# A change to a kernel

A Trainium2 kernel in raw Bass. Each change is traced through the code before it is run; then its result is given, and at the end why.

## The inputs

From the reference program:

~~~python
kernel_name = 'mk_sandwich_d1_jaxref_r4_2120cc'
_drawn_inputs = setup_inputs
def setup_inputs(seed: int=0):
    np.random.seed(seed)
    _w = jnp.asarray
    def _L0_attn_setup():
        import jax, jax.numpy as jnp
        import numpy as np
        DIM = 512
        HIDDEN = 1024
        BATCH = 4
        SEQ = 512
        key = jax.random.key(seed)
        ks = jax.random.split(key, 4)
        scale_in = 1.0 / np.sqrt(DIM)
        scale_out = 1.0 / np.sqrt(HIDDEN)
        return {'x': jax.random.normal(ks[0], (BATCH, SEQ, DIM), dtype=jnp.float32), 'W_in': jax.random.normal(ks[1], (HIDDEN, DIM), dtype=jnp.float32) * scale_in, 'b_in': jnp.zeros((HIDDEN,), dtype=jnp.float32), 'W_out': jax.random.normal(ks[2], (DIM, HIDDEN), dtype=jnp.float32) * scale_out, 'b_out': jnp.zeros((DIM,), dtype=jnp.float32), 'gamma': jnp.ones((HIDDEN,), dtype=jnp.float32), 'beta': jnp.zeros((HIDDEN,), dtype=jnp.float32)}
    _L0_attn_in = _L0_attn_setup()
    def _L0_ffn_setup():
        import jax, jax.numpy as jnp
        import numpy as np
        B, S, H, I = (1, 64, 512, 1536)
        def _quantized_matmul(x, w, scale):
            wq = w.astype(jnp.float8_e4m3fn).astype(x.dtype)
            y = jnp.einsum('bsi,io->bso', x, wq)
            return y * scale
        key = jax.random.key(seed)
        ks = jax.random.split(key, 7)
        return {'x': jax.random.normal(ks[0], (B, S, H), dtype=jnp.float32), 'gate_w': jax.random.normal(ks[1], (H, I), dtype=jnp.float32) * 0.02, 'up_w': jax.random.normal(ks[2], (H, I), dtype=jnp.float32) * 0.02, 'down_w': jax.random.normal(ks[3], (I, H), dtype=jnp.float32) * 0.02, 'gate_scale': jax.random.uniform(ks[4], (I,), dtype=jnp.float32, minval=0.5, maxval=1.5), 'up_scale': jax.random.uniform(ks[5], (I,), dtype=jnp.float32, minval=0.5, maxval=1.5), 'down_scale': jax.random.uniform(ks[6], (H,), dtype=jnp.float32, minval=0.5, maxval=1.5)}
    _L0_ffn_in = _L0_ffn_setup()
    _d = {'L0_attn_x': _L0_attn_in['x'], 'L0_attn_W_in': _L0_attn_in['W_in'], 'L0_attn_b_in': _L0_attn_in['b_in'], 'L0_attn_W_out': _L0_attn_in['W_out'], 'L0_attn_b_out': _L0_attn_in['b_out'], 'L0_attn_gamma': _L0_attn_in['gamma'], 'L0_attn_beta': _L0_attn_in['beta'], 'L0_ffn_gate_w': _L0_ffn_in['gate_w'], 'L0_ffn_up_w': _L0_ffn_in['up_w'], 'L0_ffn_down_w': _L0_ffn_in['down_w'], 'L0_ffn_gate_scale': _L0_ffn_in['gate_scale'], 'L0_ffn_up_scale': _L0_ffn_in['up_scale'], 'L0_ffn_down_scale': _L0_ffn_in['down_scale']}
    _x0 = _d['L0_attn_x']
    _d['L0_attn_x'] = jax.random.normal(jax.random.fold_in(jax.random.key(seed), 1), (2, 1024, 512), dtype=_x0.dtype)
    del _x0
    return _d
def setup_inputs(seed=0):
    import zlib
    import numpy as np
    out = dict(_drawn_inputs(seed))
    spreads = {'L0_attn_b_in': (0.0, 0.1),
     'L0_attn_b_out': (0.0, 0.1),
     'L0_attn_gamma': (1.0, 0.2),
     'L0_attn_beta': (0.0, 0.1)}
    factors = {}
    for name, (base, spread) in spreads.items():
        noise = np.random.default_rng([zlib.crc32(name.encode()), seed]).standard_normal(out[name].shape)
        drawn = base * np.exp(spread * noise) if base else spread * noise
        out[name] = jnp.asarray(drawn.astype(out[name].dtype))
    for name, factor in factors.items():
        out[name] = (out[name] * factor).astype(out[name].dtype)
    return out
~~~

## The kernel

This version passes the check below. Parts that the changes do not touch are left out, as marked.

~~~python
from contextlib import ExitStack
from dataclasses import dataclass, field
import concourse.bass as bass
from concourse import mybir
P = 128
F32 = mybir.dt.float32
F32R = mybir.dt.float32r
I32 = mybir.dt.int32
ALU = mybir.AluOpType
ACT = mybir.ActivationFunctionType
AX_X = mybir.AxisListType.X
LN_EPS = 1e-5
# ... lines 13 to 41 left out
class Timetable:
    def __init__(self, last_step):
        self.jobs = {}
        self.last_step = last_step
        self.tensor_before = None
    def add(self, engine, name, steps, after, rank, two_ports=False, no_ports=False):
        self.jobs[name] = Job(engine, steps, list(after), rank, two_ports, no_ports)
    def tensor(self, name, steps, after, rank=0.0):
        after = list(after)
        if self.tensor_before is not None:
            after.append((self.tensor_before, 0.0))
        self.tensor_before = name
        self.add("tensor", name, steps, after, rank)
    def lay(self):
        open_jobs = {e: [] for e in ENGINE_FREE}
        for name, job in self.jobs.items():
# ... lines 58 to 66 left out
        free = dict(ENGINE_FREE)
        shared_until, pool_until = -60.0, -60.0
        tick = -600
        while len(begin) < len(self.jobs) or running:
# ... lines 71 to 79 left out
            for engine, names in open_jobs.items():
# ... lines 81 to 96 left out
                if engine == "gpsimd" and job.steps > 1 and not job.no_ports and any(
                        self.jobs[v].two_ports and self.jobs[v].ready <= now and self.jobs[v].rank < job.rank
                        for v in open_jobs["vector"]):
# ... lines 100 to 106 stand in the diff
                if engine == "vector" and job.two_ports:
# ... lines 108 to 111 left out
U_STEPS, Y_STEPS, TRANSPOSE_STEPS, GATE_UP_STEPS, DOWN_STEPS, FIRST_U_STEPS, ROUND_STEPS = 7.0, 14.0, 1.0, 3.9, 1.9, 7.4, 2.8
ROOT_STEPS, NORM_STEPS, RESIDUAL_STEPS, LOW_STEPS = 1.7, 2.8, 2.8, 1.6
SIDE_STEPS = 0.95
BEHIND_TENSOR, BEHIND_SIDE, BEHIND_POOL = 1.0, 0.3, 0.5
ISSUE_STEPS, LOAD_STEPS, LOAD_LANDS = 1.0, 1.5, 7.0
# ... lines 117 to 138 stand in the diff
    TH = T // batch
    def side(engine, name, after, rank, steps=SIDE_STEPS, two_ports=False):
        t.add(engine, name, steps, after, rank, two_ports)
    def rank(n, k):
        return 100.0 * n + k
    def pair(*name):
        return [(*name, h) for h in range(2)]
    def norm_x(n, after, k):
        for b in range(batch):
            for h in range(2):
                side("vector", ("x_half", n, b, h), after, k)
            side("vector", ("x_whole", n, b), [(v, 0.0) for v in pair("x_half", n, b)], k)
# ... lines 151 to 170 stand in the diff
        side("vector", ("y_whole", n, b), [(v, 0.0) for v in pair("y_half", n, b)], k)
        side("gpsimd", ("y_root", n, b), [(("y_whole", n, b), 0.2)], k, ROOT_STEPS)
# ... lines 173 to 179 stand in the diff
                side("vector", ("residual", n, b, h), [(("y_norm", n, b, h), 0.2)], k, two_ports=True)
# ... lines 181 to 187 left out
    def transpose_x1(n, b, after, k):
        t.tensor(("t2", n, b), TRANSPOSE_STEPS, [(v, 0.2) for v in pair("r_norm", n, b)] + after, k)
        for h in range(2):
# ... lines 191 to 209 stand in the diff
        if n < LAST:
            side("gpsimd", ("z_norm", n, b), [(("z_root", n, b), 0.0)], k, NORM_STEPS)
            done = [("z_norm", n, b)]
        else:
            for h in range(2):
                side("vector", ("z_norm", n, b, h), [(("z_root", n, b), BEHIND_POOL)], k, two_ports=True)
            done = pair("z_norm", n, b)
        if n < LAST or b < batch - 1:
            side("gpsimd", ("z_add", n, b), [(v, 0.2) for v in done], k, RESIDUAL_STEPS)
        else:
            for h in range(2):
                side("vector", ("z_add", n, b, h), [(v, 0.2) for v in done], k)
    def load(name, after, parts=1):
        t.add("sync", name, ISSUE_STEPS * parts, after, 0.0)
# ... lines 224 to 235 stand in the diff
    def weights():
        before = {}
        def behind(strand, name):
            after = [(before[strand], 0.0)] if strand in before else []
            before[strand] = name
            return after
        for i in range(NP):
# ... lines 243 to 250 left out
            if by_transfer(i):
# ... lines 252 to 257 left out
                t.add("gpsimd", ("settle", i), SETTLE_ISSUE_STEPS,
# ... lines 259 to 264 stand in the diff
                j = bank_before(i)
# ... lines 266 to 271 left out
            for h in range(2):
                side("vector", ("peak", i, h), done(i) + behind("peak", ("peak", i, h)) + [(peaks_from, 0.0)], PEAK_RANK + 0.01 * i)
# ... lines 274 to 279 stand in the diff
    for j in range(KH):
# ... lines 281 to 284 left out
        for jj in range(4):
            side("scalar", ("first_u_copy", q, jj), [(("first_u", q), BEHIND_TENSOR)], 0)
    norm_x(1, x_landed[1], -2)
    for b in range(batch):
# ... lines 289 to 295 stand in the diff
        x_landed[n] = load(("x_load", n), [(("t1", n - 1, b), X_BEHIND if n < 4 else 0.3) for b in range(batch)], parts=batch)
        norm_x(n, x_landed[n], rank(n - 1, 10) if n > 2 else X2)
# ... lines 298 to 358 stand in the diff
        down(LAST, i, rank(NB, 9))
# ... lines 360 to 366 left out
def recurrent_sandwich_kernel(nc, x, w_in_t, w_out_t, b_in, beta, gamma, b_out, gate_w, up_w, down_w,
                              gate_scale, up_scale, down_scale, identity, out):
    batch, seq, dim = x.shape
    hidden = w_in_t.shape[1]
    inner = gate_w.shape[1]
    KD = dim // P
    KH = hidden // P
    KI = inner // P
    T = 128
    NB = seq // T
    LAST = NB - 1
    CH = KH * batch
    RING = 2 * T
    TOK = batch * T
    HALF = dim // 2
    TH = T // batch
    QUADS = KH // 4
    MS = KH // 2
# ... lines 385 to 387 left out
    with ExitStack() as ctx:
        def sb(name, shape, dt=F32):
            return ctx.enter_context(nc.sbuf_tensor(name, shape, dt))
        def ps(name, shape):
            return ctx.enter_context(nc.psum_tensor(name, shape, F32))
        def sem(name):
            return ctx.enter_context(nc.semaphore(name))
        w_in_sb = sb("w_in_sb", [P, KD, hidden])
# ... lines 396 to 402 left out
        cols = sb("cols", [P, 3, KH])
# ... lines 404 to 408 left out
        pieces = []
# ... lines 410 to 417 left out
        NP = len(pieces)
# ... lines 419 to 421 left out
        x_norm_t = sb("x_norm_t", [P, KD, TOK])
        pairs = sb("pairs", [P, RING, CH, 2])
        pairs_by_batch = pairs[:, :, :, :].rearrange("p s (b j) k -> p s b j k", b=batch)
        x_res = [sb(f"x_res{i}", [P, batch, dim]) for i in range(2)]
        y = sb("y", [P, batch, dim])
# ... lines 427 to 433 stand in the diff
        fused_lo = sb("fused_lo", [P, NF, TOK], F32R)
        z = sb("z", [P, batch, dim])
        OWN = 3
        raw_own = sb("raw_own", [P, OWN, dim])
        raw = [raw_own[:, r, :] for r in range(OWN)] + [z[:, b, :] for b in range(batch)] + [
            x_res[1][:, b, :] for b in range(batch)] + [x1_norm[:, b, :] for b in range(batch)]
        EARLY_RAW, LATE_RAW, EARLY = len(raw), len(raw) - 2 * batch, GATE_UP_PIECES
        raw_of = [i % EARLY_RAW if i < EARLY else (i - EARLY) % LATE_RAW for i in range(NP)]
        raw_use = [raw_of[:i].count(raw_of[i]) for i in range(NP)]
        def raw_before(i):
            return max((j for j in range(i) if raw_of[j] == raw_of[i]), default=None)
        NR = 4
        rounders_own = sb("rounders", [P, NR, dim], F32R)
        rounders = [rounders_own[:, r, :] for r in range(NR)] + [
            x1_lo[:, b * KD // 2:(b + 1) * KD // 2, :].rearrange("p k t -> p (k t)") for b in range(batch)]
        rounder_of = [i % len(rounders) if i < EARLY else (i - EARLY) % NR for i in range(NP)]
# ... lines 450 to 455 left out
        norms = sb("norms", [P, 10, batch])
# ... lines 457 to 470 stand in the diff
            return max((j for j in bank_of if j < i and bank_of[j] == bank_of[i]), default=None)
# ... lines 472 to 474 left out
        s_w_in_in = [sem(f"s_w_in_in{m}") for m in range(MS)]
        s_w_out_in = sem("s_w_out_in")
        s_ident_in = sem("s_ident_in")
        s_raw_in = [sem(f"s_raw_in{r}") for r in range(EARLY_RAW)]
# ... lines 479 to 483 left out
        s_cleared = sem("s_cleared")
        s_bias = sem("s_bias")
# ... lines 486 to 488 left out
        s_peak = sem("s_peak")
# ... lines 490 to 495 stand in the diff
        s_blank = sem("s_blank")
# ... lines 497 to 504 left out
        s_x_norm_t = sem("s_x_norm_t")
# ... lines 506 to 513 stand in the diff
        s_x1 = sem("s_x1")
# ... lines 515 to 520 left out
        s_fused = sem("s_fused")
# ... lines 522 to 541 left out
        def z_normed(tile):
# ... lines 543 to 562 stand in the diff
            return max(i for i in range(EARLY) if raw_of[i] == r)
        def last_in_rounder(r):
            return max(i for i in range(NP) if rounder_of[i] == r)
        def last_rounded_in(bank):
            return tensor_pieces(max(i for i in bank_of if bank_of[i] == bank) + 1)
        at = timetable(NB, T, batch, KH, KI, NP, raw_before, bank_before, rounder_before, PEAKS_FROM)
# ... lines 569 to 577 left out
        def _(eng):
# ... lines 579 to 603 left out
            def load_late():
# ... lines 605 to 609 left out
                for j in range(KH):
# ... lines 611 to 617 stand in the diff
                if n >= 2:
                    eng.wait_ge(s_out_ready, batch * (n - 1))
                for b in range(batch):
                    eng.dma_start(x_res[n % 2][b:P:batch, :, :], x_blocks[n][b]).then_inc(s_x_res_in, 16)
# ... lines 622 to 640 left out
        def _(eng):
# ... lines 642 to 647 left out
            def transpose_x():
                for n in range(NB):
# ... lines 650 to 661 stand in the diff
                            ins = eng.transpose(bank[:, k * P:(k + 1) * P], x_in[:, b, k * P:(k + 1) * P],
                                                ident[:, :])
                        ins.then_inc(s_t1, 1)
            def project_first_u():
                for m in range(MS):
                    yield HEAD + FIRST["first_u"][m]
                    if m == 0:
                        eng.wait_ge(s_x_norm_t, 1)
# ... lines 670 to 677 left out
                for quad in range(QUADS):
# ... lines 679 to 681 left out
                    eng.wait_ge(s_first_u, quad + 1)
# ... lines 683 to 688 left out
                    ins.then_inc(s_u_psum, 1)
            def project_u():
# ... lines 691 to 712 stand in the diff
                for n in range(NB):
                    for b in range(batch):
                        for part in range(4):
                            yield at["y", n, b, part]
# ... lines 717 to 725 stand in the diff
                                    eng.wait_ge(s_x1_lo, batch * (LAST - 1) + b + 1)
                            for j in range(2 * part, 2 * part + 2):
                                ins = eng.matmul(wide[b][:, :],
# ... lines 729 to 731 left out
                        ins.then_inc(s_y_psum, 1)
            def transpose_x1():
                for n in range(NB):
                    for b in range(batch):
                        yield at["t2", n, b]
# ... lines 737 to 743 stand in the diff
                            eng.wait_ge(s_y_copied, 2 * (tile + 1))
                        for k in range(KD):
                            ins = eng.transpose(x1_bank(n, b)[:, k * P:(k + 1) * P], x1_norm[:, b, k * P:(k + 1) * P],
                                                ident[:, :])
                        ins.then_inc(s_t2, 1)
            def gate_up_products():
                for p in range(NB):
                    for i in range(KI):
# ... lines 752 to 754 left out
                            eng.wait_ge(s_x1_lo, batch * (p + 1))
# ... lines 756 to 767 stand in the diff
                                    ins = eng.matmul(gate_up[g][:, v, :], w_q[:, k, i * P:(i + 1) * P],
                                                     part[:, k, :], start=(k == 0 and part is x1_hi),
                                                     stop=(k == KD - 1 and part is x1_lo))
                        ins.then_inc(s_gate_up, 1)
            def down_products():
                for p in range(NB):
                    for i in range(KI):
# ... lines 775 to 781 left out
                        for b in range(batch):
# ... lines 783 to 791 left out
                            if i == KI - 1:
                                ins.then_inc(s_z_psum, 1)
                        if i < KI - 1:
                            ins.then_inc(s_down, 1)
            def round_weights():
                for i in bank_of:
# ... lines 798 to 800 left out
                        eng.wait_ge(s_signed_ident, 2)
# ... lines 802 to 809 stand in the diff
                               ).then_inc(s_rounded, 1)
# ... lines 811 to 813 left out
        def _(eng):
            def clear():
# ... lines 816 to 844 stand in the diff
            def whole_stats(w, tile):
# ... lines 846 to 1030 left out
        def _(eng):
            def warm_up():
# ... lines 1033 to 1035 left out
                eng.wait_ge(s_bias, 1)
# ... lines 1037 to 1041 left out
            def copy_x():
                for n in range(NB):
# ... lines 1044 to 1054 stand in the diff
                        ins.then_inc(s_x_norm_t, 1)
            def copy_first_u():
                parts = [(0, m, wide[m], 2) for m in range(MS)] + [(1, quad, wide[quad], 4) for quad in range(QUADS)]
                for part, (g, m, bank, columns) in enumerate(parts):
                    for jj in range(columns):
                        yield HEAD + FIRST["first_u_copy"][m] + jj if g == 0 else at["first_u_copy", m, jj]
                        j = columns * m + jj
                        if jj == 0:
                            eng.wait_ge(s_u_psum, part + 1)
# ... lines 1064 to 1067 left out
                                ACT.Identity, bias=u_bias[:, j:j + 1])
                    ins.then_inc(s_first_u, 1)
# ... lines 1070 to 1088 stand in the diff
                for t in range(NB * T):
# ... lines 1090 to 1097 stand in the diff
                        for h in range(2):
# ... lines 1099 to 1149 left out
        def _(eng):
            def prepare():
                yield HEAD
                eng.memset(minus_half[:, :], -0.5).then_inc(s_minus_half, 1)
                eng.wait_ge(s_minus_half, 1)
# ... lines 1155 to 1192 left out
            def low_parts():
                for p in range(NB):
                    for i in range(KI):
                        yield at["low", p, i]
                        f = i % NF
                        eng.wait_ge(s_fused_hi, KI * p + i + 1)
                        eng.tensor_tensor(fused_lo[:, f, :], fused[:, f, :],
                                          fused_hi[:, f, :].bitcast(F32), ALU.subtract).then_inc(s_fused_lo, 1)
            def add_constants():
                for i in range(NP):
                    if not by_transfer(i):
                        continue
                    yield at["add", i]
                    eng.wait_ge(s_raw_in[raw_of[i]], 16 * (raw_use[i] + 1))
                    eng.wait_ge(s_constant, i + 1)
                    eng.dma_start(raw[raw_of[i]], rounders[rounder_of[i]].bitcast(F32),
                                  accum_op=ALU.add).then_inc(s_summed[raw_of[i]], 16)
            def settle_weights():
                for i in range(NP):
                    if not by_transfer(i):
                        continue
                    yield at["settle", i]
# ... lines 1215 to 1221 stand in the diff
            weave(*strands)
# ... lines 1223 to 1255 left out
~~~

## The check

Each version is built for the chip and then run in the instruction-level simulator with its race detector on. The run must end, and the outputs must be finite and agree with the reference within bounds. A version can fail by a data race, a semaphore race, a deadlock, NaN or inf, wrong values, a read of memory that it has not written, or a refusal by the build. The simulator fills memory that was never written with NaN and refuses most reads of bytes that still belong to an earlier tile. The race detector takes semaphore waits and drains, with what follows from them, as order. Queue order serves between TensorE's matmuls and transposes, except in the row-tile case below; on another engine it does not order a compute instruction's write after an earlier compute instruction's read, whatever the distance. It also counts as data races, when nothing orders them, two engines on one PSUM bank and 32-partition quadrant, reads included; two matmuls from different row tiles of one tiling mode into one bank and quadrant; and two Pool instructions in which different Q7 cores both read or both write the same 16 partitions, the cores being counted from each operand's start partition. A wait on an engine's compute instruction covers its earlier compute instructions. Most reads of SBUF or PSUM bytes last written under another tensor's name are refused, padding included.

## Change 1, to the kernel above

~~~diff
--- before.py
+++ after.py
@@ -100,7 +100,10 @@
                     continue
                 names.remove(name)
                 begin[name] = now
-                free[engine] = now + job.steps
+                steps = job.steps
+                if engine not in ("vector", "scalar") and 0 <= now < self.last_step:
+                    steps *= PACE
+                free[engine] = now + steps
                 running.append((free[engine], name))
                 if engine == "gpsimd" and not job.no_ports:
                     pool_until = free[engine]
@@ -117,22 +120,39 @@
 ADD_ISSUE_STEPS, SETTLE_ISSUE_STEPS, SUM_STEPS, SUM_LANDS = 2.2, 1.9, 3.0, 6.0
 ENGINE_FREE = {"tensor": -4.0, "vector": -18.0, "scalar": -1.5, "gpsimd": -20.0, "sync": -24.0, "dma": -9.5}
 LAG = 3
+NG, NF = 2, 3
+PACE = 1.05
 DOWN_RANK, NEGATE_RANK, ISSUE_RANK, PEAK_RANK, FIRST_X1_RANK = 20.0, 0.0, -2.0, 150.0, -4.0
-Y_AT_CHUNK = (3, 10)
-LATE_Y_AT_CHUNK = {0: (4, 12), 1: (4, 11), 5: (2, 8), 6: (3, 11)}
+FIRST_Y_AT_CHUNK = 4
+BETWEEN = {
+    1: {1: "y023", 8: "y1", 10: "x0 x1", 12: "u0", 14: "u1", 15: "u2 t0 u3 t1 Y001"},
+    2: {1: "y023", 7: "y1", 9: "x0 x1", 10: "u0", 12: "u1", 14: "u2", 15: "u3 t0 t1 Y0"},
+    3: {5: "y1", 7: "x0 x1", 8: "u0", 9: "u1", 11: "u2", 14: "u3", 15: "Y001 t0 t1 Y023"},
+    4: {3: "y101", 4: "y123", 6: "x0 x1", 7: "u0", 8: "u1", 9: "u2", 10: "u3", 14: "Y001", 15: "Y023 t0 t1 Y1"},
+    5: {12: "t0", 13: "t1", 14: "Y001", 15: "Y023"},
+    6: {4: "y1", 12: "t0 t1"},
+}
 GATE_UP_PIECES = 24
 TENSOR_FIRST = 16
 X2 = -1.2
 X_BEHIND = 8.0
-PEAKS_FROM = 60.0
+PEAKS_FROM = 120.0
 WARM_PRODUCTS = 4
+POOL_PIECES = (7, 11, 15, 19, 23)
+ADD_STEPS, LIFT_RANK = 2.7, 0.0
 W_OUT_FROM, W_OUT_EVERY = 8.0, 6.0
 def by_transfer(i):
     return i >= 28 or i in (9, 13, 17, 21)
+def by_pool(i):
+    return i in POOL_PIECES
+def pool_pieces(i):
+    return sum(by_pool(k) for k in range(i))
+def by_tensor(i):
+    return not by_transfer(i) and not by_pool(i)
 def transfer_pieces(i):
     return sum(by_transfer(k) for k in range(i))
 def tensor_pieces(i):
-    return i - transfer_pieces(i)
+    return sum(by_tensor(k) for k in range(i))
 def timetable(NB, T, batch, KH, KI, NP, raw_before, bank_before, rounder_before, peaks_from):
     t = Timetable(NB * T)
     LAST = NB - 1
@@ -151,20 +171,27 @@
             side("gpsimd", ("x_root", n, b), [(("x_whole", n, b), 0.2)], k, ROOT_STEPS)
             side("gpsimd", ("x_norm", n, b), [(("x_root", n, b), 0.0)], k, NORM_STEPS)
     def transpose_x(n, b, k):
-        t.tensor(("t1", n, b), TRANSPOSE_STEPS, [(("x_norm", n, b), 0.2)], k)
+        after = [(v, 0.2) for v in pair("y_copy", n - 2, b)] if n >= 4 else []
+        if n == 3:
+            after = [(("fuse", 0, KI - NG + b), 0.2)]
+        t.tensor(("t1", n, b), TRANSPOSE_STEPS, [(("x_norm", n, b), 0.2)] + after, k)
         for h in range(2):
             side("scalar", ("t1_copy", n, b, h), [(("t1", n, b), 0.5)], k)
     def project_u(n, m, k):
-            after = [((*("t1_copy", n, b), h), 0.2) for b in range(batch) for h in range(2)]
+            g = m // 2
+            after = [(v, 0.2) for v in pair("t1_copy", n, g)]
             if m >= 2:
                 after += [(("u_copy", n, m - 2, q), 0.2) for q in range(4)]
             t.tensor(("u", n, m), U_STEPS, after, k)
+            free = [((n - 2) * T + TH * (g + 1), 1.0)] if n > 1 else []
             for q in range(4):
-                side("scalar", ("u_copy", n, m, q), [(("u", n, m), BEHIND_TENSOR)], k)
-    def project_y(n, b, k):
-        for part in range(4):
+                side("scalar", ("u_copy", n, m, q), [(("u", n, m), BEHIND_TENSOR)] + free, k)
+    def project_y(n, b, k, parts=range(4)):
+        for part in parts:
             t.tensor(("y", n, b, part), Y_STEPS / 4,
                      [(T * n + TH * (b + 1), 0.5)] + (w_out_landed + rows_landed if (n, b) == (0, 0) else []), k)
+        if 3 not in parts:
+            return
         for h in range(2):
             side("vector", ("y_copy", n, b, h), [(("y", n, b, 3), BEHIND_TENSOR)], k)
             side("vector", ("y_half", n, b, h), [(("y_copy", n, b, h), 0.0)], k)
@@ -173,7 +200,8 @@
         for h in range(2):
             side("vector", ("y_norm", n, b, h), [(("y_root", n, b), BEHIND_POOL)], k, two_ports=True)
         if n < LAST or b < batch - 1:
-            side("gpsimd", ("residual", n, b), [(v, 0.2) for v in pair("y_norm", n, b)], k, RESIDUAL_STEPS)
+            side("gpsimd", ("residual", n, b),
+                 [(v, 0.2) for v in pair("y_norm", n, b)] + [(("landed", "x_res", n), LOAD_LANDS)], k, RESIDUAL_STEPS)
             summed = [("residual", n, b)] * 2
         else:
             for h in range(2):
@@ -191,19 +219,19 @@
             side("scalar", ("x1_high", n, b, h), [(("t2", n, b), 0.5)], k)
             side("vector", ("x1_low", n, b, h), [(("t2", n, b), 0.5)] + [(v, 0.4) for v in pair("x1_high", n, b)], k)
     def gate_up(p, i, after, k):
-        if KI * p + i >= 3:
-            after = after + [(("fuse", *divmod(KI * p + i - 3, KI)), 0.1)]
+        if KI * p + i >= NG:
+            after = after + [(("fuse", *divmod(KI * p + i - NG, KI)), 0.1)]
         t.tensor(("gate_up", p, i), GATE_UP_STEPS, after, k)
         side("scalar", ("gate", p, i), [(("gate_up", p, i), BEHIND_TENSOR)], k)
         side("vector", ("fuse", p, i), [(("gate", p, i), BEHIND_SIDE)], k)
-        before = [(("down", *divmod(KI * p + i - 3, KI)), 0.1)] if KI * p + i >= 3 else []
+        before = [(("down", *divmod(KI * p + i - NF, KI)), 0.1)] if KI * p + i >= NF else []
         side("scalar", ("high", p, i), [(("fuse", p, i), BEHIND_SIDE)] + before, k)
         side("gpsimd", ("low", p, i), [(("high", p, i), 0.1)], k, LOW_STEPS)
     def down(p, i, k, after=()):
         t.tensor(("down", p, i), DOWN_STEPS, [(("low", p, i), 0.1), *after], k)
-    def norm_z(n, b, after, k):
+    def norm_z(n, b, after, k, k_copy=None):
         for h in range(2):
-            side("vector", ("z_copy", n, b, h), [(after, BEHIND_TENSOR)], k)
+            side("vector", ("z_copy", n, b, h), [(after, BEHIND_TENSOR)], k if k_copy is None else k_copy)
             side("vector", ("z_half", n, b, h), [(("z_copy", n, b, h), 0.0)], k)
         side("vector", ("z_whole", n, b), [(v, 0.0) for v in pair("z_half", n, b)], k)
         side("gpsimd", ("z_root", n, b), [(("z_whole", n, b), 0.2)], k, ROOT_STEPS)
@@ -224,12 +252,18 @@
         t.add("dma", ("landed", *name), LOAD_STEPS * parts, [(name, 0.0)], 0.0)
         return [(("landed", *name), LOAD_LANDS)]
     def done(i):
+        if by_pool(i):
+            return [(("drop", i), 0.3)]
         return [(("settled", i), SUM_LANDS)] if by_transfer(i) else [(v, 0.2) for v in pair("take", i)]
     def read(i):
+        if by_pool(i):
+            return [(("drop", i), 0.3)]
         return [(("settled", i), SUM_LANDS)] if by_transfer(i) else [(("round", i), 0.3)]
     def unrounded(i):
         if by_transfer(i):
             return [(("summed", i), SUM_LANDS)] + [(v, 0.2) for v in pair("negate", i)]
+        if by_pool(i):
+            return [(("drop", i), 0.3)]
         return [(("round", i), 0.3)]
     def converted(pieces):
         return [v for i in pieces for v in done(i)]
@@ -259,6 +293,10 @@
                       [(("summed", i), SUM_LANDS)] + [(v, 0.2) for v in pair("negate", i)]
                       + behind("settle", ("settle", i)), ISSUE_RANK, no_ports=True)
                 t.add("dma", ("settled", i), SUM_STEPS, [(("settle", i), 0.0)], 0.0)
+            elif by_pool(i):
+                side("gpsimd", ("lift", i), [(("constant", i), 0.3)] + behind("lift", ("drop", i)), LIFT_RANK + 0.01 * i,
+                     ADD_STEPS)
+                side("gpsimd", ("drop", i), [(("lift", i), 0.1)], LIFT_RANK + 0.01 * i, ADD_STEPS)
             else:
                 k = -1 + 0.01 * i if i < TENSOR_FIRST else 98 + 0.01 * i
                 after = [(("constant", i), 0.2)] + behind("round", ("round", i))
@@ -274,6 +312,8 @@
         for step in range(4):
             after = [(v, 0.0) for v in pair("peak", NP - 1)] if step == 0 else [(("guard", step - 1), 0.0)]
             side("vector", ("guard", step), after + (done(NP - 1) if step == 3 else []), PEAK_RANK)
+    for n in range(2):
+        load(("x_res", n), [(T * n + 40.0, 0.0)], parts=batch)
     x_landed = {1: load(("x_load", 1), [(-18.0, 0.0)], parts=batch)}
     rows_landed = load(("rows",), [(2.0, 0.0)], parts=3)
     w_out_landed = []
@@ -289,7 +329,7 @@
         transpose_x(1, b, -1.5)
     for m in range(2):
         project_u(1, m, 3)
-    project_y(0, 0, 60)
+    project_y(0, 0, -4.5)
     for m in range(2, KH // 2):
         project_u(1, m, 3)
     def next_x(n):
@@ -298,61 +338,84 @@
     next_x(2)
     for b in range(batch):
         transpose_x(2, b, rank(1, 0))
+    project_u(2, 0, 3.5)
+    project_u(2, 1, 3.5)
     project_y(0, 1, -5)
-    project_u(2, 0, rank(1, 4))
-    project_u(2, 1, rank(1, 4))
     def split_next(p, tiles):
         for b in tiles:
             if p == 0:
-                scaled = [(("take", i, h), 0.1) for i in range(NP) if not by_transfer(i) for h in range(2)]
+                scaled = [(("take", i, h), 0.1) for i in range(NP) if by_tensor(i) for h in range(2)]
             elif p < LAST - 1:
                 scaled = [((*("z_copy", p - 1, b), h), 0.1) for h in range(2)]
             else:
                 scaled = [(("y_copy", p, b, h), 0.1) for h in range(2)]
-            transpose_x1(p, b, scaled, rank(p + 1, 5) if p > 0 else FIRST_X1_RANK)
+            transpose_x1(p, b, scaled, rank(p, 6) if p > 1 else rank(p + 1, 5) if p > 0 else FIRST_X1_RANK)
+    def lay_first(p, n):
+        split_next(0, [0])
+        for m in range(2, KH // 2):
+            project_u(n, m, rank(n - 1, 4))
+        split_next(0, [1])
+        next_x(n + 1)
+        low = [(v, 0.2) for b in range(batch) for v in pair("x1_low", p, b)]
+        for i in range(KI):
+            after = list(low) if i == 0 else []
+            if i % 4 == 0:
+                after += converted(range(2 * i, 2 * i + 8))
+            if i == 2:
+                after += converted(i for i in range(NP) if by_tensor(i))
+            if i == FIRST_Y_AT_CHUNK:
+                project_y(p + 1, 0, rank(n - 1, 6))
+            gate_up(p, i, after, rank(n - 1, 7) + 0.1 * i)
+            if i >= LAG:
+                down(p, i - LAG, rank(n - 1, 7) + 0.1 * i, after=converted([GATE_UP_PIECES + i - LAG]))
+        project_y(p + 1, 1, rank(n - 1, 6))
+        for i in range(KI - LAG, KI):
+            if i == KI - LAG:
+                for b in range(batch):
+                    transpose_x(3, b, rank(n, 0))
+            if i == KI - 1:
+                project_u(3, 0, rank(n, 4))
+            down(p, i, rank(n - 1, 9), after=converted([GATE_UP_PIECES + i]))
+        project_u(3, 1, rank(n, 4))
+        split_next(1, [0])
+        project_u(3, 2, rank(n, 4))
+        split_next(1, [1])
+        project_u(3, 3, rank(n, 4))
+        project_y(2, 0, rank(n, 6), [0, 1])
+    def lay_between(p, item):
+        kind, number = item[0], int(item[1])
+        parts = [int(c) for c in item[2:]] or range(4)
+        if kind == "y":
+            project_y(p + 1, number, rank(p + 1, 8), parts)
+        elif kind == "Y":
+            project_y(p + 2, number, rank(p + 2, 6), parts)
+        elif kind == "x":
+            transpose_x(p + 3, number, rank(p + 1, 0))
+        elif kind == "u":
+            project_u(p + 3, number, rank(p + 1, 4))
+        elif kind == "t":
+            split_next(p + 1, [number])
+    lay_first(0, 2)
     for p in range(LAST):
         n = p + 2
+        if p > 0:
+            if n + 1 <= LAST:
+                next_x(n + 1)
+            for i in range(KI + LAG + 1):
+                for item in BETWEEN[p].get(i, "").split():
+                    lay_between(p, item)
+                if i < KI:
+                    low = [(v, 0.2) for b in range(batch) for v in pair("x1_low", p, b)] if i == 0 else []
+                    gate_up(p, i, low, rank(n - 1, 4.5) + 0.01 * i)
+                if LAG <= i < KI + LAG:
+                    down(p, i - LAG, rank(n - 1, 7 if i < KI else 9) + 0.1 * i)
+        for b in range(batch):
+            norm_z(p, b, ("down", p, KI - 1), rank(n - 1, 20) if p > 0 else rank(n, 30), rank(n - 1, 5) if p > 0 else None)
         if n <= LAST:
-            for m in range(2 if p == 0 else 1, KH // 2):
-                if m == 2:
-                    split_next(p, range(batch) if p > 0 else [0])
-                if m == 3 and p == 0:
-                    split_next(p, [1])
-                project_u(n, m, rank(n - 1, 4))
-        if n + 1 <= LAST:
-            next_x(n + 1)
-        low = [((*("x1_low", p, b), h), 0.2) for b in range(batch) for h in range(2)]
-        for i in range(KI):
-            after = list(low) if i == 0 else []
-            if p == 0 and i % 4 == 0:
-                after += converted(range(2 * i, 2 * i + 8))
-            if p == 0 and i == 2:
-                after += converted(i for i in range(NP) if not by_transfer(i))
-            for b in range(batch):
-                if i == LATE_Y_AT_CHUNK.get(p, Y_AT_CHUNK)[b]:
-                    project_y(p + 1, b, rank(n - 1, 6))
-            gate_up(p, i, after, rank(n - 1, 7) + 0.1 * i)
-            if i >= LAG:
-                down(p, i - LAG, rank(n - 1, 7) + 0.1 * i, after=converted([GATE_UP_PIECES + i - LAG]) if p == 0 else ())
-        for i in range(KI - LAG, KI):
-            if i == KI - LAG and KI == LATE_Y_AT_CHUNK.get(p, Y_AT_CHUNK)[1]:
-                project_y(p + 1, 1, rank(n - 1, 6))
-            if n + 1 <= LAST and i == KI - LAG:
-                for b in range(batch):
-                    transpose_x(n + 1, b, rank(n, 0))
-            if n + 1 <= LAST and i == KI - 1:
-                project_u(n + 1, 0, rank(n, 4))
-            if p == LAST - 2 and i == KI - 1:
-                split_next(p + 1, range(batch))
-            if p == LAST - 1 and i == KI - LAG + 1:
-                split_next(LAST, [0])
-            down(p, i, rank(n - 1, 9), after=converted([GATE_UP_PIECES + i]) if p == 0 else ())
-        for b in range(batch):
-            norm_z(p, b, ("down", p, KI - 1), rank(n, 30))
-    split_next(LAST, [batch - 1])
+            load(("x_res", n), [(("z_add", p, b), 0.2) for b in range(batch)], parts=batch)
     for i in range(KI):
         low = [((*("x1_low", LAST, b), h), 0.2) for b in range(batch) for h in range(2)] if i == 0 else []
-        gate_up(LAST, i, low, rank(NB, 7) + 0.1 * i)
+        gate_up(LAST, i, low, rank(LAST, 4.5) + 0.01 * i)
         if i >= LAG:
             down(LAST, i - LAG, rank(NB, 7) + 0.1 * i)
     for i in range(KI - LAG, KI):
@@ -427,7 +490,6 @@
         x1_norm = sb("x1_norm", [P, batch, dim])
         x1_hi = sb("x1_hi", [P, KD, TOK], F32R)
         x1_lo = sb("x1_lo", [P, KD, TOK], F32R)
-        NF = 3
         gated = sb("gated", [P, NF, TOK])
         fused = sb("fused", [P, NF, TOK])
         fused_hi = sb("fused_hi", [P, NF, TOK], F32R)
@@ -457,14 +519,13 @@
         var_eps = {w: norms[:, i, :] for i, w in enumerate("xyrz")}
         rstd = {w: norms[:, 4 + i, :] for i, w in enumerate("xyrz")}
         minus_mean = {w: norms[:, 8 + i, :] for i, w in enumerate("xz")}
-        recur = ps("recur", [P, 2, CH, 2])
-        preact = recur[:, 0, :, :]
-        factors = recur[:, 1, :, :]
+        recur = [ps(f"recur{b}", [P, 2, KH, 2]) for b in range(batch)]
+        preact = [recur[b][:, 0, :, :] for b in range(batch)]
+        factors = [recur[b][:, 1, :, :] for b in range(batch)]
         wide = [ps(f"wide{i}", [P, 512]) for i in range(4)]
-        NG = 3
         gate_up = [ps(f"gate_up{i}", [P, 2, TOK]) for i in range(NG)]
-        round_banks = [gate_up[NG - 1][:, :, :].rearrange("p v t -> p (v t)"), wide[2][:, :], wide[3][:, :]]
-        bank_of = {i: tensor_pieces(i) % len(round_banks) for i in range(NP) if not by_transfer(i)}
+        round_banks = [wide[2 + b][:, :] for b in range(batch)]
+        bank_of = {i: tensor_pieces(i) % len(round_banks) for i in range(NP) if by_tensor(i)}
         def sums_into_raw(i):
             return sum(by_transfer(j) and raw_of[j] == raw_of[i] for j in range(i + 1))
         def bank_before(i):
@@ -490,6 +551,8 @@
         s_constant = sem("s_constant")
         s_rounded = sem("s_rounded")
         s_taken = sem("s_taken")
+        s_lifted = sem("s_lifted")
+        s_dropped = sem("s_dropped")
         s_summed = [sem(f"s_summed{r}") for r in range(EARLY_RAW)]
         s_settled = [sem(f"s_settled{r}") for r in range(EARLY_RAW)]
         s_negated = sem("s_negated")
@@ -506,8 +569,8 @@
         s_u_psum = sem("s_u_psum")
         s_u_rows = sem("s_u_rows")
         s_first_u = sem("s_first_u")
-        s_preact = sem("s_preact")
-        s_state = sem("s_state")
+        s_preact = [sem(f"s_preact{b}") for b in range(batch)]
+        s_state = [sem(f"s_state{b}") for b in range(batch)]
         s_y_psum = sem("s_y_psum")
         s_y_copied = sem("s_y_copied")
         s_y_norm = sem("s_y_norm")
@@ -543,20 +606,28 @@
             return tile + 1 if tile < batch * LAST else 2 * (tile + 1) - batch * LAST
         def x1_bank(n, b):
             return wide[b] if n >= LAST - 1 else wide[2 + b]
+        def x_bank(n, b):
+            return wide[b][:, :] if n >= 4 else gate_up[b][:, :, :].rearrange("p v t -> p (v t)")
         def wait_rounded(eng, i):
             if by_transfer(i):
                 eng.wait_ge(s_settled[raw_of[i]], 16 * sums_into_raw(i))
+            elif by_pool(i):
+                eng.wait_ge(s_dropped, pool_pieces(i + 1))
             else:
                 eng.wait_ge(s_taken, 2 * tensor_pieces(i + 1))
         def wait_raw_read(eng, i):
             if by_transfer(i):
                 eng.wait_ge(s_settled[raw_of[i]], 16 * sums_into_raw(i))
+            elif by_pool(i):
+                eng.wait_ge(s_dropped, pool_pieces(i + 1))
             else:
                 eng.wait_ge(s_rounded, tensor_pieces(i + 1))
         def wait_constant_read(eng, i):
             if by_transfer(i):
                 eng.wait_ge(s_summed[raw_of[i]], 16 * sums_into_raw(i))
                 eng.wait_ge(s_negated, 2 * transfer_pieces(i + 1))
+            elif by_pool(i):
+                eng.wait_ge(s_dropped, pool_pieces(i + 1))
             else:
                 eng.wait_ge(s_rounded, tensor_pieces(i + 1))
         def last_in_raw(r):
@@ -611,7 +682,7 @@
                     yield at["w_out", j]
                     eng.dma_start(w_out_sb[:, j, :], w_out_t[j * P:(j + 1) * P, :]).then_inc(s_w_out_in, 16)
             def load_residual(n):
-                yield T * n + 40.0
+                yield at["x_res", n]
                 if n == 1:
                     for b in range(batch):
                         wait_raw_read(eng, last_in_raw(OWN + batch + b))
@@ -650,12 +721,14 @@
                     for b in range(batch):
                         yield at["t1", n, b]
                         tile = n * batch + b
-                        bank = gate_up[b][:, :, :].rearrange("p v t -> p (v t)")
+                        bank = x_bank(n, b)
                         if tile == 0:
                             eng.wait_ge(s_ident_in, 16)
                         eng.wait_ge(s_x_norm, x_normed(tile))
-                        if n >= 3:
-                            eng.wait_ge(s_fused, KI * (n - 2) - (NG - b) + 1)
+                        if n >= 4:
+                            eng.wait_ge(s_y_copied, 2 * (batch * (n - 2) + b + 1))
+                        elif n == 3:
+                            eng.wait_ge(s_fused, KI - NG + b + 1)
                         elif n > 0:
                             eng.wait_ge(s_x_norm_t, batch * (n - 1) + b + 1)
                         for k in range(KD):
@@ -691,22 +764,24 @@
                 for n in range(1, NB):
                     for m in range(MS):
                         yield at["u", n, m]
-                        bank = m % 2
-                        if m == 0:
-                            eng.wait_ge(s_x_norm_t, batch * (n + 1))
+                        g, bank = divmod(m, QUADS)
+                        if bank == 0:
+                            eng.wait_ge(s_x_norm_t, batch * n + g + 1)
                         if m >= 2:
                             eng.wait_ge(s_u_rows, MS * (n - 1) + m - 1)
                         elif n == 1:
                             eng.wait_ge(s_first_u, MS + bank + 1)
-                        else:
+                        elif n == 2 and bank == 1:
+                            eng.wait_ge(s_u_rows, MS)
+                        elif n <= 3:
                             eng.wait_ge(s_y_copied, 2 * (batch * (n - 2) + bank + 1))
-                        if n == 1 and m == 2:
-                            eng.wait_ge(s_y_copied, 2)
-                        for jj in range(2):
-                            j = 2 * m + jj
+                        if (n, m) in ((1, 2), (2, 3)):
+                            eng.wait_ge(s_y_copied, 2 * n)
+                        for jj in range(4):
+                            j = 4 * bank + jj
                             for k in range(KD):
-                                ins = eng.matmul(wide[bank][:, jj * TOK:(jj + 1) * TOK],
-                                                 w_in_sb[:, k, j * P:(j + 1) * P], x_norm_t[:, k, :],
+                                ins = eng.matmul(wide[bank][:, jj * P:(jj + 1) * P],
+                                                 w_in_sb[:, k, j * P:(j + 1) * P], x_norm_t[:, k, g * P:(g + 1) * P],
                                                  start=(k == 0), stop=(k == KD - 1))
                         ins.then_inc(s_u_psum, 1)
             def project_y():
@@ -717,9 +792,12 @@
                             if part == 0:
                                 if n == 0 and b == 0:
                                     eng.wait_ge(s_w_out_in, 16 * KH)
-                                eng.wait_ge(s_state, n * T + (b + 1) * TH)
+                                for c in range(batch):
+                                    eng.wait_ge(s_state[c], n * T + (b + 1) * TH)
                                 if n == 0 and b == 0:
                                     eng.wait_ge(s_u_rows, 1)
+                                elif n == 0:
+                                    eng.wait_ge(s_u_rows, MS + 2)
                                 elif n < LAST:
                                     eng.wait_ge(s_u_rows, MS * n + 2 + b + 1)
                                 else:
@@ -737,7 +815,7 @@
                         tile = n * batch + b
                         eng.wait_ge(s_x1_norm, 2 * (tile + 1))
                         if n == 0:
-                            eng.wait_ge(s_taken, 2 * last_rounded_in(1 + b))
+                            eng.wait_ge(s_taken, 2 * last_rounded_in(b))
                         elif n < LAST - 1:
                             eng.wait_ge(s_z_scaled, 2 * (tile - batch + 1))
                         else:
@@ -756,12 +834,10 @@
                         if p == 0 and i % 4 == 0:
                             for piece in range(2 * i, 2 * i + 8):
                                 wait_rounded(eng, piece)
-                        if i < batch and p < LAST - 1:
+                        if i < NG and p < 2:
                             eng.wait_ge(s_x_norm_t, batch * (p + 2) + i + 1)
-                        elif chunk >= NG:
+                        else:
                             eng.wait_ge(s_fused, chunk - NG + 1)
-                        else:
-                            eng.wait_ge(s_taken, 2 * last_rounded_in(0))
                         for v, w_q in enumerate((gate_q, up_q)):
                             for k in range(KD):
                                 for part in (x1_hi, x1_lo):
@@ -802,8 +878,8 @@
                     eng.wait_ge(s_constant, i + 1)
                     if before is not None:
                         eng.wait_ge(s_taken, 2 * tensor_pieces(before + 1))
-                    elif bank_of[i] > 0:
-                        eng.wait_ge(s_first_u, 2 + bank_of[i])
+                    else:
+                        eng.wait_ge(s_first_u, 3 + bank_of[i])
                     eng.matmul(bank, ident[:, :], raw[raw_of[i]], start=True, stop=False)
                     eng.matmul(bank, signed_ident[:, 0, :], rounders[rounder_of[i]], start=False, stop=False)
                     eng.matmul(bank, signed_ident[:, 1, :], rounders[rounder_of[i]], start=False, stop=True
@@ -816,29 +892,32 @@
                 yield HEAD
                 eng.memset(warm[:, :], 0.0).then_inc(s_warm, 1)
                 eng.memset(fused[:, 0:2, :], 0.0).then_inc(s_blank, 1)
-                eng.memset(factors, 0.0).then_inc(s_cleared, 1)
+                for b in range(batch):
+                    eng.memset(factors[b], 0.0).then_inc(s_cleared, 1)
                 eng.memset(pairs[:, RING - 1, :, 0], 0.0).then_inc(s_cleared, 1)
             def prepare_bias():
                 yield HEAD + 3
                 eng.wait_ge(s_small_in, 48)
                 eng.tensor_tensor(u_bias[:, :], cols[:, 0, :], cols[:, 1, :], ALU.add).then_inc(s_bias, 1)
-                eng.wait_ge(s_cleared, 2)
+                eng.wait_ge(s_cleared, batch + 1)
                 for b in range(batch):
-                    eng.tensor_copy(factors[:, b * KH:(b + 1) * KH, 1], cols[:, 2, :]).then_inc(s_bias, 1)
+                    eng.tensor_copy(factors[b][:, :, 1], cols[:, 2, :]).then_inc(s_bias, 1)
             def recurrence():
                 for t in range(NB * T):
                     yield t - 0.01
                     if t < T and t % TH == 0:
                         eng.wait_ge(s_first_u, MS + QUADS * (t // TH))
-                    elif t % T == 0:
-                        eng.wait_ge(s_u_rows, MS * (t // T))
-                    if t == 0:
-                        eng.wait_ge(s_bias, 1 + batch)
-                    else:
-                        eng.wait_ge(s_state, t)
-                    eng.tensor_tensor_scan(preact.rearrange("p c k -> p (c k)"), factors.rearrange("p c k -> p (c k)"),
-                                           pairs[:, (t - 1) % RING, :, :].rearrange("p c k -> p (c k)"), 0.0,
-                                           ALU.mult, ALU.add).then_inc(s_preact, 1)
+                    elif t % TH == 0:
+                        eng.wait_ge(s_u_rows, QUADS * ((t - T) // TH + 1))
+                    for b in range(batch):
+                        if t == 0:
+                            eng.wait_ge(s_bias, 1 + batch)
+                        else:
+                            eng.wait_ge(s_state[b], t)
+                        eng.tensor_tensor_scan(preact[b].rearrange("p c k -> p (c k)"),
+                                               factors[b].rearrange("p c k -> p (c k)"),
+                                               pairs[:, (t - 1) % RING, b * KH:(b + 1) * KH, :].rearrange(
+                                                   "p c k -> p (c k)"), 0.0, ALU.mult, ALU.add).then_inc(s_preact[b], 1)
             def half_stats(w, src, tile, h):
                 b = tile % batch
                 eng.bn_stats(stats[w][:, b, h, :], src[:, b, halves(h)]).then_inc(s_stats[w], 1)
@@ -1044,11 +1123,13 @@
                     for b in range(batch):
                         for h in range(2):
                             yield at["t1_copy", n, b, h]
-                            bank = gate_up[b][:, :, :].rearrange("p v t -> p (v t)")
+                            bank = x_bank(n, b)
                             if h == 0:
                                 eng.wait_ge(s_t1, n * batch + b + 1)
-                                if b == 0 and n > 0:
-                                    eng.wait_ge(s_u_psum, MS * n + QUADS)
+                                if n == 1:
+                                    eng.wait_ge(s_u_psum, MS + QUADS * b)
+                                elif n > 1:
+                                    eng.wait_ge(s_u_psum, MS * (n - 1) + QUADS * (b + 2))
                             ks = slice(h * KD // 2, (h + 1) * KD // 2)
                             ins = eng.copy(x_norm_t[:, ks, b * P:(b + 1) * P],
                                            bank[:, halves(h)].rearrange("p (k t) -> p k t", t=P))
@@ -1070,19 +1151,20 @@
             def copy_u():
                 for n in range(1, NB):
                     for m in range(MS):
-                        for q in range(2 * batch):
-                            yield at["u_copy", n, m, q]
-                            jj, g = divmod(q, batch)
-                            j = 2 * m + jj
-                            if q == 0:
+                        g, bank = divmod(m, QUADS)
+                        for jj in range(4):
+                            yield at["u_copy", n, m, jj]
+                            j = 4 * bank + jj
+                            if jj == 0:
                                 eng.wait_ge(s_u_psum, MS * n + QUADS + m + 1)
-                                if m == 0 and n > 1:
-                                    eng.wait_ge(s_preact, (n - 1) * T)
+                                if bank == 0 and n > 1:
+                                    for c in range(batch):
+                                        eng.wait_ge(s_preact[c], (n - 2) * T + (g + 1) * TH)
                             for first, count, slots in input_slots(n * T + g * TH, n * T + (g + 1) * TH):
-                                at_bank = jj * TOK + g * P + first * batch
+                                at_bank = jj * P + first * batch
                                 ins = eng.activation(
                                     pairs_by_batch[:, slots, :, j, 1].rearrange("p s b -> p (s b)"),
-                                    wide[m % 2][:, at_bank:at_bank + count * batch], ACT.Identity,
+                                    wide[bank][:, at_bank:at_bank + count * batch], ACT.Identity,
                                     bias=u_bias[:, j:j + 1])
                         ins.then_inc(s_u_rows, 1)
             def recurrence():
@@ -1090,8 +1172,10 @@
                     yield t - 0.01
                     if t % TH == 0 and t >= RING:
                         eng.wait_ge(s_y_psum, (t - RING) // TH + 1)
-                    eng.wait_ge(s_preact, t + 1)
-                    eng.activation(pairs[:, t % RING, :, 0], preact[:, :, 1], ACT.Tanh).then_inc(s_state, 1)
+                    for b in range(batch):
+                        eng.wait_ge(s_preact[b], t + 1)
+                        eng.activation(pairs[:, t % RING, b * KH:(b + 1) * KH, 0], preact[b][:, :, 1],
+                                       ACT.Tanh).then_inc(s_state[b], 1)
             def high_x1():
                 for n in range(NB):
                     for b in range(batch):
@@ -1215,7 +1299,20 @@
                     eng.wait_ge(s_negated, 2 * transfer_pieces(i + 1))
                     eng.wait_ge(s_summed[raw_of[i]], 16 * sums_into_raw(i))
                     eng.dma_start(pieces[i][1], raw[raw_of[i]], accum_op=ALU.add).then_inc(s_settled[raw_of[i]], 16)
-            strands = [prepare(), low_parts(), add_constants(), settle_weights()]
+            def round_pieces():
+                for i in range(NP):
+                    if not by_pool(i):
+                        continue
+                    yield at["lift", i]
+                    eng.wait_ge(s_raw_in[raw_of[i]], 16 * (raw_use[i] + 1))
+                    eng.wait_ge(s_constant, i + 1)
+                    eng.tensor_tensor(raw[raw_of[i]], raw[raw_of[i]], rounders[rounder_of[i]].bitcast(F32),
+                                      ALU.add).then_inc(s_lifted, 1)
+                    yield at["drop", i]
+                    eng.wait_ge(s_lifted, pool_pieces(i + 1))
+                    eng.tensor_tensor(pieces[i][1], raw[raw_of[i]], rounders[rounder_of[i]].bitcast(F32),
+                                      ALU.subtract).then_inc(s_dropped, 1)
+            strands = [prepare(), low_parts(), round_pieces(), add_constants(), settle_weights()]
             for b in range(batch):
                 strands += [roots("x", b, "x_root"), roots("y", b, "y_root"), roots("r", b, "r_root"),
                             roots("z", b, "z_root"), normalize_x(b), normalize_z(b), add_residual(b), add_x1(b)]
~~~

### Trace

1. The diff in order.
   - `lay`: `PACE` stretches the steps of the non-vector, non-scalar engines.
   - Constants: `NG, NF = 2, 3`, `BETWEEN`, `POOL_PIECES`, `by_pool`, `by_tensor`.
   - `timetable`: t1 for n>=4 depends on y copies. u is split by batch half g. y is laid in parts. Residual loads become jobs. Lift and drop jobs are added. The laying order is rebuilt by `lay_first` and `lay_between`.
   - PSUM: `recur` becomes two tensors and `gate_up` drops from three to two. `round_banks` becomes wide[2] and wide[3].
   - Semaphores: `s_preact` and `s_state` are per batch; `s_lifted` and `s_dropped` are new.
   - TensorE: `x_bank` uses wide[b] for n>=4. The waits of t1, u, y, t2, gate_up and round change.
   - VectorE and ScalarE: scan and tanh run per batch, and the waits of `copy_x` and `copy_u` change.
   - Pool: `round_pieces` is added.

2. Sizes: batch=2, KD=4, KH=8, KI=12, T=128, TH=64, NB=8, LAST=7, RING=256, TOK=256, QUADS=2, MS=4. PSUM names total 2 recur + 4 wide + 2 gate_up = 8, as 1+4+3 before. Each u group is four 128-column slices, 512 fp32, one bank.

3. Recurrence. At t=0 the scans wait `s_bias` 3. At t>0 scan b waits `s_state[b]` t, so tanh t-1 has read preact[b] and written its state. The tanh waits `s_preact[b]` t+1. At t=128 the input wait is 2·(0+1)=2, meaning u(1,0) and u(1,1), which are all j of g=0. At t=256 it is 6, u(2,1). The last, t=960, asks 2·(13+1)=28, u(7,3). These agree with `s_u_rows`.

4. Could a u copy overwrite inputs not yet scanned? Group n=2, g=0 fills steps 256 to 319, the ring places of steps 0 to 63. The line `eng.wait_ge(s_preact[c], (n - 2) * T + (g + 1) * TH)` asks 64 for both c, so those scans are finished.

5. x_norm_t reuse: `copy_x` for n=2, b=0 waits `s_u_psum` 4+4=8, which is u(1,1), the last reader of half 0. For b=1 it waits 10, u(1,3). For n=1 it waits 4 and 6, the two groups of first-u parts. These cover the readers.

6. gate_up banks: t1(3,b) waits `s_fused` 11+b, chunks 10 and 11, the last users of banks 0 and 1. gate_up(1,0) and (1,1) wait `s_x_norm_t` 7 and 8, t1(3) copied out. gate_up(0,2) waits fused 1. From p=2 t1 no longer uses these banks, and `chunk - NG + 1` covers the previous user.

7. Pool rounding: `lift` waits the load and the constant, and `drop` waits `s_lifted` of its own piece. Five pieces give counts 1 to 5, matching `pool_pieces(i + 1)`. All operands are SBUF, which Pool may use. Readers go through `wait_rounded`, and raw and rounder reuse through the extended helpers. Tensor rounding in wide[2] first waits `s_first_u` 3, and in wide[3] it waits 4; these are the first-u parts there.

8. wide[0] and wide[1], early. u(1,0) and u(1,1) wait first-u 5 and 6. y(0,0) waits u_rows 1. u(1,2) waits y_copied 2. u(2,0) waits only y_copied 2 and x_norm_t 5, although u(1,2) was in wide[0]. Is that copy covered? The ScalarE jobs `u_copy(1,2,*)` have rank 3 and are ready over seven steps before `t1_copy(2,0)`, rank 100. They therefore precede it on that queue, and x_norm_t 5 covers them. u(2,1) waits u_rows 4. y(0,1) waits 6. u(2,3) waits y_copied 4. All hold.

9. wide[0] and wide[1] from n=4. `x_bank(n, b)` is now wide[b]. t1(4,b) waits y_copied 10 or 12, y(2,b). Then u(n,0) waits x_norm_t 2n+1, the copy of t1(n,0) out of wide[0]. For u(n,1), g=0 and bank=1: `if bank == 0` fails, `m >= 2` fails, `n == 1` fails, `n == 2 and bank == 1` fails, and `n <= 3` fails. No printed wait runs for it, yet its matmuls overwrite wide[1], which ScalarE reads in `t1_copy(n,1,h)`. That copy's count is x_norm_t 2n+2, first asked for by u(n,2). Does another wait on the TensorE queue cover it?

10. n=4, laid in p=1: x at 10, u0 at 12, u1 at 14. Before u(4,1) stands down(1,10), which needs low(1,10), then high(1,10) on ScalarE, whose gate_up follows t1(4,1). The copies have rank 200 against 204.6 and are ready earlier, so high(1,10) follows them. It is covered indirectly.

11. n=5, p=2: x at 9, u0 at 10, u1 at 12. gate_up(2,11) comes before u(5,1) and waits `s_fused` 34, fuse(2,9). That follows gate(2,9), whose gate_up ran after t1(5,1). The copies have rank 300 against 304.59 and stand ahead of gate(2,9). It is covered too.

12. n=6, p=3: x at 7, u0 at 8, u1 at 9. The queue is gate_up(3,6), down(3,3), t1(6,0), t1(6,1), gate_up(3,7), down(3,4), u(6,0), gate_up(3,8), down(3,5), u(6,1). After t1(6,1) the waits are these:
   - gate_up(3,7) on fuse(3,5), and down(3,4) on low(3,4).
   - u(6,0) on x_norm_t 13, the copy of half 0 only.
   - gate_up(3,8) on `s_fused` 43, fuse(3,6).
   - down(3,5) on low(3,5).

   Every chunk awaited had its gate_up before t1(6).

13. Could fuse(3,6) still lie behind the copy, through a scan's wait on `s_state`? Take gate_up(3,6) ending at E. gate(3,6) is ready at E+1 and fuse(3,6) near E+2.3. down(3,3) and the two t1 end near E+4, so `t1_copy(6,1,0)` starts no earlier than about E+4.5 and its second half a step later. Fuse rank 404.56 precedes the y(4,1) work at 408 and the x work at 510. The z work of p=2, ranks 305 and 320, belongs to the start of p=3. So fuse(3,6) precedes the copy, and no chain reaches it. Part of the lay code is left out; this ordering rests on the printed ranks and lags.

14. n=7, p=4: x at 6, u0 at 7, u1 at 8 repeats the distance. gate_up(4,7) waits fuse(4,5), which is earlier than t1(7,1). The same pair is open again. The long u(n,0) makes the copy finish first in time, but time is no order to the detector. The Trainium skill's PSUM page has two engines on one bank and quadrant as a collision and asks for a semaphore guard by bank.

15. Remaining places: t2(6,b) and t2(7,b) use wide[b] behind `s_y_copied`; t2 for n from 1 to 5 waits `s_z_scaled`; y(7,b) waits `s_x1_lo`. y parts appear once each and in order for every (n,b), and t2 likewise. The y count asked at t=512, (512-256)/64+1=5, is y(2,0), which needs only state 320, so no cycle appears.

16. Weighing: scan, ring, gate_up and Pool waits close. The open place is u(6,1), then u(7,1), writing wide[1] with nothing ordering it after ScalarE's read of the transposed x half. Values would probably still be right, so the forecast is a PSUM data race reported at that bank.

Verdict before the run: it fails with a data race (chance of passing: 14 in 100).

### Result

The version failed with a data race.

~~~text
PsumBankConflict: PSUM bank conflict (core 0): PE WRITE(wide1) and the earlier Activation READ(wide1) both use PSUM bank 3, partitions 0-31, and nothing orders them: the earlier instruction is Activation instruction #1666 and engine PE is only synchronized with Activation instructions through #1660.
Prior Instruction I-12071 : ACT TensorCopy out=[dt.float32@x_norm_t_set+640:[[1024, 128], [256, 2], [1, 128]]] in=[dt.float32@wide1_set+256:[[512, 128], [1, 256]]]  update:S[s_x_norm_t]++1
Current Instruction I-2017 :  PE Matmult out=[dt.float32@wide1_set:[[512, 128], [1, 128]]] in=[dt.float32@x_norm_t_set:[[1024, 128], [1, 128]], dt.float32@w_in_sb_set+512:[[4096, 128], [1, 128]]] start_tensor_calc=True stop_tensor_calc=False tile_size=(128, 128) tile_position=(0, 0) 
~~~

## Trying a fix

Step 9 found it. I-12071, ACT #1666, is `copy_x` b=1, h=1 (640 = 2·256+128); I-2017, at `w_in` offset 512, is j=4, g=0, hence u(n,1), with ACT known through #1660. A wait for 2n+2 must precede it, for every n>=4.

~~~diff
--- before.py
+++ after.py
@@ -776,4 +776,6 @@
                         elif n <= 3:
                             eng.wait_ge(s_y_copied, 2 * (batch * (n - 2) + bank + 1))
+                        else:
+                            eng.wait_ge(s_x_norm_t, batch * n + bank + 1)
                         if (n, m) in ((1, 2), (2, 3)):
                             eng.wait_ge(s_y_copied, 2 * n)
~~~

For n>=4 the new branch asks 2n+1 at bank 0, already awaited, and 2n+2 at bank 1, the increment of I-12071's kind, so wide[1] is read out before u(n,1). That copy needs only t1(n,1) and u(n-1,3), both earlier on TensorE, and should precede u_copy(n,0) on ScalarE by rank, so a deadlock is unlikely. The remaining risk is a later fault, in n=7 or the tail, that this race hid. Chance of passing: 82 in 100.

The patched version passed the check.

The run confirms that the added wait closes the reported race and that neither a deadlock nor another fault follows it in the simulator; it was not run on a chip. It does not show which n failed. "A wait for 2n+2 must precede it, for every n>=4" is too strong: steps 10 and 11 find n=4 and n=5 covered indirectly. The patch is a cure; TensorE gives up starting u(n,1) before the copy of half 1.

## Why change 1 failed

The deciding rule, in the message and on the Trainium skill's PSUM page alike, is that two engines on one bank and quadrant need order. Before the change, x was transposed in gate_up banks, `batch * (n + 1)` was awaited at m == 0, and `s_y_copied` covered wide[1]. On a chip an overlap raises `PSUM_COLLISION` and mostly gives the reader wrong data; whether the two accesses would overlap there was not tested.

The trace in hindsight. The trace's forecast was right. Step 9 decided it by walking the branches for u(n,1), and steps 12 and 13 argued that no other wait reaches the copy at n=6. Step 1's "batch half g" is loose: g picks the steps from `n * T + g * TH`, and each half holds both batches.

The message settles that the copy is unordered for at least one n; it names none, and n=6 is likely. The open pair at n=7 (step 14) stays unconfirmed, since the patched version waits there too. Step 13 leans partly on left-out lay code, as it says; the orders by rank in steps 8, 10 and 11 and in the try lean on it too, without saying so. The remark in step 14 that the long u(n,0) makes the copy finish first in time is an estimate from the timetable's step lengths, which no run measured.

To carry over. When a change moves work into another PSUM bank, take every later access of that bank by a different engine through its if/elif chain for each value of its indices, and find the wait that covers the earlier engine's last access. A wait for that instruction or for a later compute instruction on the same engine covers it, directly or through other waits; a wait for an earlier one, as here for the copy of half 0, does not.
